# A change to a kernel

A Trainium2 kernel in raw Bass. Each change is traced through the code before it is run; then its result is given, and at the end why.

## The inputs

From the reference program:

~~~python
kernel_name = 'mk_gnn_resnorm_d4_gnn_r16_d8a6ab'
~~~

The reference program's inputs, by name, type and shape:

~~~text
x: float32 [6250, 128]
src: int32 [206250]
dst: int32 [206250]
edge_attr_50: float32 [206250, 50]
edge_type_16: int32 [206250]
edge_weight: float32 [206250]
node_type_8: int32 [6250]
L0_gnn_W: float32 [128, 128]
L0_gnn_att_src: float32 [4, 32]
L0_gnn_att_dst: float32 [4, 32]
L0_gnn_gat_bias: float32 [128]
L0_gnn_skip_W: float32 [128, 128]
L0_gnn_skip_b: float32 [128]
L0_gnn_ln_g: float32 [128]
L0_gnn_ln_b: float32 [128]
L1_gnn_Wlin: float32 [128, 128]
L1_gnn_blin: float32 [128]
L1_gnn_gamma: float32 [128]
L1_gnn_beta: float32 [128]
L1_gnn_Wg: float32 [128, 128]
L1_gnn_bg: float32 [128]
L2_gnn_type_emb: float32 [8, 128]
L2_gnn_Wk: float32 [256, 128]
L2_gnn_Wq: float32 [256, 128]
L2_gnn_Wv: float32 [256, 128]
L2_gnn_rel_scale: float32 [16, 8]
L2_gnn_Wo: float32 [128, 128]
L2_gnn_bo: float32 [128]
L2_gnn_Wskip: float32 [256, 128]
L2_gnn_gamma: float32 [128]
L2_gnn_beta: float32 [128]
L3_gnn_mlp_w1: float32 [128, 50]
L3_gnn_mlp_b1: float32 [128]
L3_gnn_mlp_w2: float32 [128, 128]
L3_gnn_mlp_b2: float32 [128]
L3_gnn_lin1_w: float32 [128, 128]
L3_gnn_lin2_w: float32 [128, 128]
L3_gnn_lin2_b: float32 [128]
L3_gnn_lin_w: float32 [128, 128]
L3_gnn_lin_b: float32 [128]
~~~

## The kernel

This version passes the check below. Parts that the changes do not touch are left out, as marked.

~~~python
from contextlib import ExitStack
import numpy as np
import concourse.bass as bass
from concourse import mybir
F32 = mybir.dt.float32
BF16 = mybir.dt.bfloat16
I32 = mybir.dt.int32
U32 = mybir.dt.uint32
ALU = mybir.AluOpType
ACT = mybir.ActivationFunctionType
AX = mybir.AxisListType
P = 128
N = 6250
E = 206250
KT = 4
SLOTS = 4
ROUND = KT * SLOTS
NR = -(-E // (P * ROUND))
T = NR * ROUND
# ... lines 20 to 25 left out
CN = CT * P
NC = -(-(N + P) // CN)
NP = NC * CN
NT = NP // P
HALF = ROUND // 2
RW = ROUND * P
PAIRS = NR // 2
RELQ = -(-NR // 4)
DEEP = 2 * SLOTS
H0, C0 = 4, 32
H2, C2 = 8, 16
# ... lines 37 to 42 left out
GW = P + Z0
KVW = 2 * P + H2
NTYPE, NREL, NG = 8, 16, 50
PIECES = 3
TY = 64 + NTYPE
BIG = 1e30
# ... lines 49 to 55 stand in the diff
    def mark(self, ins):
        ins.then_inc(self.sem, 1)
        self.n += 1
    def settle(self):
        self.engine.wait_ge(self.sem, self.base + self.n)
    def link(self, ins):
        self.mark(ins)
        self.settle()
class Arena:
    def __init__(self, tensor, lo, hi):
        self.t, self.at, self.hi = tensor, lo, hi
# ... lines 67 to 82 left out
def build(nc, a, out):
    ctx = ExitStack()
    with ctx:
# ... lines 86 to 88 left out
        def sem(name):
            layer_sems.append(nc.alloc_semaphore(name=name))
            return layer_sems[-1]
        passed = {e: nc.alloc_semaphore(name=f"passed_{e}") for e in ("sync", "gpsimd", "scalar", "vector", "tensor")}
        def met(engine, i=None):
            if isinstance(i, int):
                return
            name = {nc.sync: "sync", nc.gpsimd: "gpsimd", nc.scalar: "scalar", nc.vector: "vector", nc.tensor: "tensor"}[engine]
            engine.sem_inc(passed[name], 1)
# ... lines 98 to 101 left out
        def sems(name, n=SLOTS):
            return [sem(f"{name}{b}") for b in range(n)]
# ... lines 104 to 108 left out
        kv_d = scratch("hgt_kv_table", (NP, 2 * P))
        q_d = scratch("hgt_q_table", (NP, P))
        tab3_d = scratch("schnet_table", (NP, P))
        rel_d = scratch("relation_rows", (P, (T + ROUND) * H2))
        brk_d = scratch("segment_breaks", (2, TP * P * P))
        tbrk_d = scratch("tile_breaks", (2, TP * P))
        xT = sb("xT", [P, NP])
        xn = sb("xn", [P, NT, P])
        AC = sb("AC", [P, T * 2 * H0])
        PM = sb("PM", [P, T * H2])
        TMP = sb("TMP", [P, TW])
# ... lines 120 to 123 left out
        iota_f = sb("iota_f", [P, P])
        iota_p = sb("iota_p", [P, 1])
        ident = sb("ident", [P, P])
        ones = sb("ones", [P, P])
        padneg = sb("padneg", [P, ROUND])
        asd = sb("asd", [P, NT, 2 * H0])
        dinv = sb("dinv", [P, NT])
# ... lines 131 to 133 left out
        WB = sb("WB", [P, 5 * P])
        rows = sb("rows", [P, 3 * P])
# ... lines 136 to 142 left out
        PS = [ctx.enter_context(nc.psum_tensor(f"ps{i}", [P, 2, 512], F32)) for i in range(4)]
# ... lines 144 to 152 left out
        acc1 = AC[:, 0:NP]
        hkeep = AC[:, NP:2 * NP].rearrange("p (t f) -> p t f", f=P)
        def table_rows(d, c, width):
            return d[bass.ds(c * CN, CN), 0:width].rearrange("(t p) f -> p t f", p=P)
        def row_bc(name, n=P, parts=P):
            return a[name].partition_broadcast(parts)
# ... lines 159 to 166 left out
        A = Arena(TMP, 0, TW)
# ... lines 168 to 175 left out
        prev_i = A.take(TP * P, dtype=I32)
        next_i = A.take(TP * P, dtype=I32)
        rows_l = A.take(TP, P)
# ... lines 179 to 185 stand in the diff
        ip = A.take(1, dtype=I32)
        by_att = A.take(P)
        starts, stops = prev_i.bitcast(F32), next_i.bitcast(F32)
        A = Arena(AC, 0, T * 2 * H0)
        h_rows = A.take(NT, TAB0)
        piece, rest = A.take(NT, H0), A.take(NT, H0)
# ... lines 192 to 199 left out
        with nc.Block() as block:
# ... lines 201 to 250 left out
            def _(act):
# ... lines 252 to 257 left out
                for n in range(GROUPS):
                    tiles = slice(n * GROUP, n * GROUP + len(group_tiles(n)))
                    products = group_bank(n)[:, 0:len(group_tiles(n)) * ROW0].rearrange("p (t f) -> p t f", f=ROW0)
# ... lines 261 to 275 left out
            def _(dve):
# ... lines 277 to 284 left out
                s.mark(dve.tensor_copy(iota_f[:, :], iw))
                s.mark(dve.tensor_copy(iota_p[:, :], ip))
# ... lines 287 to 292 stand in the diff
                first_t, first_n, last_t, last_b, first_r = (marks[:, j, :] for j in range(5))
# ... lines 294 to 303 left out
                for hi in STORED:
                    left = asd[:, lo:hi, H0:2 * H0]
                    dve.wait_ge(evac, 2 * -(-hi // GROUP))
                    for j in range(PIECES):
                        kept = h_rows[:, lo:hi, P + H0:TAB0].bitcast(BF16)[:, :, j * H0:(j + 1) * H0]
                        sp_.link(dve.tensor_copy(kept, left))
                        if j < PIECES - 1:
                            sp_.link(dve.tensor_copy(piece[:, lo:hi, :], kept))
                            sp_.link(dve.tensor_tensor(rest[:, lo:hi, :], left, piece[:, lo:hi, :], ALU.subtract))
                            left = rest[:, lo:hi, :]
# ... lines 314 to 347 left out
        def newton(dve, s, r, v, w):
            s.link(dve.tensor_tensor(w, r, r, ALU.mult))
            s.link(dve.tensor_tensor(w, w, v, ALU.mult))
            s.link(dve.tensor_scalar(w, w, -0.5, 1.5, ALU.mult, ALU.add))
            s.link(dve.tensor_tensor(r, r, w, ALU.mult))
        def rstd_act(act, ln_done, vr, rs, var_ready, rstd_ready, count, extra=0):
# ... lines 354 to 357 left out
        def either(engine, program):
            narrow = engine.value_load(narrow_i[0:1, 0:1], min_val=0, max_val=1)
            with engine.If(narrow > 0):
                program(True)
            with engine.Else():
                program(False)
        def first_node(engine, tile):
            return engine.value_load(first_i[0:1, bass.ds(tile, 1)], min_val=0, max_val=N)
# ... lines 366 to 392 left out
        def onehot(dve, dst, n):
# ... lines 394 to 399 stand in the diff
        ohT_done, oh_done, msg_done, agg, acc_step = (sem("gat_dst_onehot"), sem("gat_onehot"), sem("gat_messages"), sem("gat_sums"), sem("gat_added"))
# ... lines 401 to 404 left out
        A = Arena(PM, T, T * H2)
# ... lines 406 to 413 left out
        A = Arena(TMP, 0, TW)
        by_node = A.take(2, GW)
# ... lines 416 to 742 left out
        ld, staged, mm, read, used, fs, acts, vrdy, rrdy, lnd, xt, xc = (sem("gat_end_loads"), sem("gat_end_staged"), sem("gat_end_products"),
            sem("gat_end_read"), sem("gat_end_used"), sem("gat_end_dve"), sem("gat_end_exp"), sem("gat_end_var"), sem("gat_end_rstd"),
            sem("gat_end_ln"), sem("gat_end_x_t"), sem("gat_end_x_copied"))
        A = Arena(PM, 0, T * H2)
# ... lines 747 to 768 left out
        def keep_x(act, c, banks, xt, xc):
            for j in range(PARTS):
                act.wait_ge(xt, PARTS * c + j + 1)
                met(act)
                nc.scalar.copy(xT[:, bass.ds(c * CN + j * PN, PN)], psv(banks[j], PN)).then_inc(xc, 1)
        with nc.Block() as block:
            @block.sync
            def _(sp):
                for j, n_ in enumerate(("L0_gnn_gat_bias", "L0_gnn_skip_b", "L0_gnn_ln_g", "L0_gnn_ln_b")):
                    sp.dma_start(rb[:, j, :], row_bc(n_)).then_inc(ld, 16)
                sp.wait_ge(ld, 64)
# ... lines 780 to 866 left out
        ld, staged, mm, lin, bs, bact, used, stored, row_free = (sem("gcn_loads"), sem("gcn_staged"), sem("gcn_products"), sem("gcn_linear"),
            sem("gcn_dve"), sem("gcn_act"), sem("gcn_used"), sem("gcn_stored"), sem("gcn_row_free"))
        A = Arena(TMP, 0, TW)
        ys = A.take(CN)
        hrow = A.take(CT, P)
        A = Arena(PM, 0, T * H2)
        x1 = A.take(NP)
        sq = A.take(N)
        with nc.Block() as block:
# ... lines 876 to 927 left out
            def _(dve):
# ... lines 929 to 944 left out
                with dve.Fori(0, NC) as c:
# ... lines 946 to 951 left out
                    dve.tensor_copy(hkeep[:, bass.ds(c * CT, CT), :], hrow).then_inc(used, 1)
        gath, oh_done, agg, acc_step = sems("gcn_gathered", DEEP), sem("gcn_onehot"), sem("gcn_sums"), sem("gcn_added")
        ty_ready, ty_done, rel_mm, rel_kept, rel_stored = (sem("gcn_edge_types"), sem("gcn_type_onehot"), sem("gcn_rel_product"), sem("gcn_rel_kept"),
                                                           sems("gcn_rel_stored", 2))
        rel_ld, rel_done = sem("gcn_rel_loads"), sem("gcn_rel_pieces")
# ... lines 957 to 977 stand in the diff
        with nc.Block() as block:
            @block.sync
            def _(sp):
                def load_types(i):
                    sp.dma_start(types, a["rel_row"][0, i * RW:(i + 1) * RW].partition_broadcast(KINDS)).then_inc(ty_ready, 16)
# ... lines 983 to 988 stand in the diff
                sp.dma_start(WB[:, 4 * P:5 * P], a["L2_gnn_Wo"]).then_inc(hp_ld, 16)
                sp.dma_start(emb_T, a["L2_gnn_type_emb_T"]).then_inc(hp_ld, 16)
                sp.dma_start(out_bias, a["L2_gnn_bo"].partition_broadcast(NTYPE)).then_inc(hp_ld, 16)
                sp.wait_ge(hp, 4)
                for j in range(3):
                    sp.dma_start(tyrow[32 * j:32 * j + NTYPE, :], a["type_row"][0].partition_broadcast(NTYPE)).then_inc(tr_ld, 16)
# ... lines 995 to 1000 stand in the diff
                    if n >= DEEP:
                        pool.wait_ge(agg, n - DEEP + 1 + SLOTS)
                    for k in range(KT):
                        pool.indirect_dma_start(out=g[n % DEEP][:, k, :], out_offset=None, in_=tab1_d,
                                                in_offset=bass.IndirectOffsetOnAxis(ap=src_idx[:, n * KT + k:n * KT + k + 1], axis=0)).then_inc(gath[n % DEEP], 16)
            @block.tensor
            def _(pe):
                pe.sem_inc(agg, SLOTS)
# ... lines 1009 to 1015 stand in the diff
                        for t in range(ROUND):
                            m = nc.tensor.matmul(rel_ps[par][:, t, :], oh16[:, par, t * P:(t + 1) * P], relb, start=True, stop=True)
                        m.then_inc(rel_mm, 1)
# ... lines 1019 to 1021 left out
                        for b in range(SLOTS):
# ... lines 1023 to 1025 left out
                            for k in range(KT):
# ... lines 1027 to 1029 left out
                                else:
# ... lines 1031 to 1050 stand in the diff
            @block.vector
            def _(dve):
                def edge_onehot(i, par):
                    dve.tensor_tensor(oh[:, par, :, :], iota_ps.unsqueeze(1).to_broadcast([P, ROUND, P]),
                                      over(lr[:, bass.ds(i * ROUND, ROUND)], P, ROUND, P), ALU.is_equal).then_inc(oh_done, 1)
# ... lines 1056 to 1058 left out
                def program(narrow):
                    def round_(j, i, par, last):
                        if not last:
                            dve.wait_ge(rel_mm, i + 1)
                            edge_types(i + 1, 1 - par)
# ... lines 1064 to 1080 stand in the diff
                        s.link(dve.tensor_scalar(above[:, j:j + 1], iota_p[0:KINDS, :], float((j + 1) * NREL), -1.0, ALU.is_ge, ALU.mult))
                    s.link(dve.scalar_tensor_tensor(kind, above[:, 0:1], float(NREL), iota_p[0:KINDS, :], ALU.mult, ALU.add))
                    s.mark(dve.scalar_tensor_tensor(rel_iota, above[:, 1:2], float(NREL), kind, ALU.mult, ALU.add))
# ... lines 1084 to 1090 left out
                def type_rows():
# ... lines 1092 to 1098 left out
                    for j in range(3):
                        part_ = T8b[32 * j:32 * j + NTYPE, :]
                        s.link(dve.tensor_copy(part_, t8))
                        if j < 2:
                            s.link(dve.tensor_copy(t8b, part_))
# ... lines 1104 to 1109 stand in the diff
                dve.sem_inc(hp, 1)
                dve.wait_ge(hp, 4)
                dve.memset(acc1, 0.0).then_inc(acc_step, 1)
                dve.tensor_copy(iota_ps, iota_f[:, :]).then_inc(acc_step, 1)
                dve.wait_ge(acc_step, 2)
                dve.sem_inc(acc_step, 6)
                rel_pieces()
# ... lines 1117 to 1317 stand in the diff
        ohT_done, oh_done, msg_done, agg, acc_step, scored = (sem("hgt_dst_onehot"), sem("hgt_onehot"), sem("hgt_messages"), sem("hgt_sums"), sem("hgt_added"),
# ... lines 1319 to 1329 left out
        A = Arena(PM, 0, T * H2)
# ... lines 1331 to 1333 left out
        A = Arena(TMP, 0, TW)
# ... lines 1335 to 1337 left out
        by_node = A.take(2, KVW - P)
        relw = A.take(2, 4, ROUND, H2)
# ... lines 1340 to 1631 left out
        var_ready, rstd_ln, rstd_ready = [[sem(f"hgt_end_{k}{j}") for j in range(2)] for k in ("var", "rstd_ln", "rstd")]
        y_ready, elu_ln, elu_ready, scaled, normed = (sem("hgt_end_y"), sem("hgt_end_relu"), sem("hgt_end_exp"), sem("hgt_end_scaled"), sem("hgt_end_x"))
        x_t, x_copied, row_mm, row_copied, stored = (sem("hgt_end_x_t"), sem("hgt_end_x_copied"), sem("sch_products"), sem("sch_copied"), sem("sch_stored"))
        bt, fs, cd, cs = sem("sch_bias"), sem("hgt_end_dve"), sem("sch_cutoff"), sem("sch_sin")
        A = Arena(TMP, 0, TW)
# ... lines 1637 to 1639 left out
        st = A.take(NT, 6)
# ... lines 1641 to 1647 left out
        reference = ref_b[:, (NR - 1) % 2, 0:1]
# ... lines 1649 to 1658 stand in the diff
                sp.dma_start(cw, a["w_et"]).then_inc(w_ld, 16)
                for n in range(GROUPS4):
                    sp.wait_ge(row_copied, n + 1)
                    sp.dma_start(tab3_d[columns_of(n), :].rearrange("(t p) f -> p t f", p=P), y[:, nodes_of(n), :]).then_inc(stored, 16)
                sp.wait_ge(stored, 16 * GROUPS4)
# ... lines 1664 to 1675 left out
            def _(pe):
                for k in range(4):
                    at, ps = sums_t(k)
# ... lines 1679 to 1698 left out
                def turn_x(n):
                    pe.wait_ge(normed, tiles_of(n)[-1] + 1)
                    if n >= 2:
                        pe.wait_ge(x_copied, n - 1)
                    for k, t_ in enumerate(tiles_of(n)):
                        m = nc.tensor.transpose(group_ps(n % 2, n)[:, k, :], xn[:, t_, :], ident[:, :])
                    m.then_inc(x_t, 1)
# ... lines 1706 to 1731 left out
                def rstds(j, k):
                    at = span_of(BATCHES[j])
                    act.wait_ge(var_ready[k], j + 1)
                    nc.scalar.activation(w["rstd"][:, at], w["var"][:, at], ACT.Ln).then_inc(rstd_ln[k], 1)
                    act.wait_ge(rstd_ln[k], j + 1)
                    nc.scalar.activation(w["rstd"][:, at], w["rstd"][:, at], ACT.Exp, scale=-0.5).then_inc(rstd_ready[k], 1)
                def exps(j):
                    for n in range(*BATCHES[j]):
                        act.wait_ge(y_ready, n + 1)
                        nc.scalar.activation(t[:, nodes_of(n), :], y[:, nodes_of(n), :], ACT.Relu, scale=-1.0).then_inc(elu_ln, 1)
                    for n in range(*BATCHES[j]):
                        act.wait_ge(elu_ln, n + 1)
                        nc.scalar.activation(t[:, nodes_of(n), :], t[:, nodes_of(n), :], ACT.Exp, scale=-1.0).then_inc(elu_ready, 1)
                def norm(j):
                    act.wait_ge(scaled, j + 1)
                    for t_ in tiles_in(BATCHES[j]):
                        nc.scalar.activation(xn[:, t_, :], t[:, t_, :], ACT.Identity, scale=w["rstd"][:, t_:t_ + 1], bias=w["shift"][:, t_:t_ + 1]).then_inc(normed, 1)
                def keep_x(n):
                    act.wait_ge(x_t, n + 1)
                    nc.scalar.copy(skip[:, nodes_of(n), :], group_ps(n % 2, n)).then_inc(x_copied, 1)
# ... lines 1752 to 1754 left out
                def finish(lo, hi):
                    keep_x(lo)
                    for n in range(lo, hi):
                        if n + 1 < hi:
                            keep_x(n + 1)
                        keep_rows(n)
# ... lines 1761 to 1830 left out
                    s.link(dve.tensor_scalar(w["shift"][:, at], w["mean2"][:, at], 0.5, None, ALU.mult))
                    for t_ in tiles_in(BATCHES[j]):
                        s.mark(dve.scalar_tensor_tensor(y[:, t_, :], t[:, t_, :], w["shift"][:, t_:t_ + 1], gamma, ALU.subtract, ALU.mult))
# ... lines 1834 to 1836 left out
                            m = dve.scalar_tensor_tensor(y[:, t_, :], y[:, t_, :], w["rstd"][:, t_:t_ + 1], beta, ALU.mult, ALU.add)
# ... lines 1838 to 1855 left out
                def scales(j):
                    dve.wait_ge(rstd_ready[1], j + 1)
                    scale_and_shift(dve, s, w, span_of(BATCHES[j]))
                    dve.sem_inc(scaled, 1)
# ... lines 1860 to 1889 left out
        z_mm, sp_act, sp_done, w_mm, msg_done, oh_done, agg, acc_step, softs = (sem("sch_z"), sem("sch_log"), sem("sch_softplus"), sem("sch_filters"),
            sem("sch_messages"), sem("sch_onehot"), sem("sch_sums"), sem("sch_added"), sem("sch_act"))
        A = Arena(PM, 0, T * H2)
# ... lines 1893 to 1897 left out
        A = Arena(TMP, after_cw, TW)
# ... lines 1899 to 1905 left out
            def _(sp):
                def load_attr(i):
                    sp.dma_start(attr[:, i % 2, :], a["attrT"][:, i * RW:(i + 1) * RW]).then_inc(attr_ready[i % 2], 16)
                for i in range(2):
                    load_attr(i)
                for i in range(NR - 2):
                    sp.wait_ge(z_mm, (i + 1) * SLOTS)
                    load_attr(i + 2)
# ... lines 1914 to 2012 left out
        ld, mm, used, fs, acts, vrdy, rrdy, lnd, z_act, st = (sem("sch_end_loads"), sem("sch_end_products"), sem("sch_end_used"), sem("sch_end_dve"),
            sem("sch_end_soft"), sem("sch_end_var"), sem("sch_end_rstd"), sem("sch_end_ln"), sem("sch_end_log"), sem("sch_end_stored"))
        A = Arena(TMP, 0, TW)
# ... lines 2016 to 2023 left out
            def _(sp):
                sp.dma_start(lb, row_bc("L3_gnn_lin_b")).then_inc(ld, 16)
                with sp.Fori(0, NC) as c:
                    sp.wait_ge(used, c + 1)
                    met(sp)
                    sp.dma_start(table_rows(out, c, P), xn[:, bass.ds(c * CT, CT), :]).then_inc(st, 16)
                sp.wait_ge(st, 16 * NC)
# ... lines 2031 to 2080 left out
    def edges(v, fill, shift=0):
# ... lines 2082 to 2118 left out
~~~

## The check

Each version is built for the chip and then run in the instruction-level simulator with its race detector on. The run must end, and the outputs must be finite and agree with the reference within bounds. A version can fail by a data race, a semaphore race, a deadlock, NaN or inf, wrong values, a read of memory that it has not written, or a refusal by the build. The simulator fills memory that was never written with NaN and refuses most reads of bytes that still belong to an earlier tile. The race detector takes semaphore waits and drains, with what follows from them, as order. Queue order serves between TensorE's matmuls and transposes, except in the row-tile case below; on another engine it does not order a compute instruction's write after an earlier compute instruction's read, whatever the distance. It also counts as data races, when nothing orders them, two engines on one PSUM bank and 32-partition quadrant, reads included; two matmuls from different row tiles of one tiling mode into one bank and quadrant; and two Pool instructions in which different Q7 cores both read or both write the same 16 partitions, the cores being counted from each operand's start partition. A wait on an engine's compute instruction covers its earlier compute instructions. Most reads of SBUF or PSUM bytes last written under another tensor's name are refused, padding included.

## Change 1, to the kernel above

~~~diff
--- before.py
+++ after.py
@@ -49,7 +49,8 @@
 LN_EPS, BN_EPS, SM_EPS = 1e-5, 1e-5, 1e-16
 LN2 = float(np.log(2.0))
 SP_CAP = 20.0
-TW = 5658
+TW = 5660
+PACE, LAG = 62, 60
 class Steps:
     def __init__(self, engine, sem, base=0):
         self.engine, self.sem, self.base, self.n = engine, sem, base, 0
@@ -179,7 +180,7 @@
         marks = A.take(5, TP, dtype=I32)
         bounds = A.take(2 * NR, dtype=I32)
         span = A.take(NR)
-        nar, away = A.take(1), A.take(1)
+        nar, away, ahead = A.take(1), A.take(1), A.take(1)
         base = A.take(TP)
         any_brk = A.take(2, TP)
         iw = A.take(P, dtype=I32)
@@ -287,6 +288,9 @@
                 s.link(dve.tensor_tensor(span, bounds[:, NR:2 * NR], bounds[:, 0:NR], ALU.subtract))
                 s.link(dve.tensor_reduce(nar, span, AX.X, ALU.max))
                 s.link(dve.tensor_scalar(nar, nar, float(P), None, ALU.is_lt))
+                s.link(dve.scalar_tensor_tensor(span, iota_f[:, 0:NR], -float(PACE), bounds[:, 0:NR], ALU.mult, ALU.add))
+                s.link(dve.tensor_reduce(ahead, span, AX.X, ALU.min))
+                s.link(dve.scalar_tensor_tensor(nar, ahead, -float(LAG), nar, ALU.is_ge, ALU.mult))
                 s.mark(dve.tensor_copy(narrow_i[:, :], nar[0:1, :]))
                 s.mark(dve.tensor_scalar(away, nar, -1.0, None, ALU.mult))
                 dve.wait_ge(ld_marks, 16)
@@ -394,6 +398,42 @@
             return dve.tensor_tensor(
                 dst, iota_f[:, :].unsqueeze(1).to_broadcast([P, KT, P]),
                 over(lr[:, bass.ds(n * KT, KT)], P, KT, P), ALU.is_equal)
+        GROUPS4 = -(-NT // KT)
+        BATCHES = ((0, 4), (4, 8), (8, GROUPS4))
+        def tiles_of(n):
+            return range(n * KT, min((n + 1) * KT, NT))
+        def tiles_in(batch):
+            return range(batch[0] * KT, min(batch[1] * KT, NT))
+        def span_of(batch):
+            return slice(batch[0] * KT, min(batch[1] * KT, NT))
+        def group_ps(bank, n):
+            return PS[bank // 2][:, bank % 2, 0:len(tiles_of(n)) * P].rearrange("p (k f) -> p k f", f=P)
+        def variance(dve, s, st, w, at):
+            me, mo = st[:, at, 1], st[:, at, 4]
+            s.mark(dve.tensor_tensor(w["diff"][:, at], me, mo, ALU.subtract))
+            s.mark(dve.scalar_tensor_tensor(w["var"][:, at], st[:, at, 2], P * LN_EPS, st[:, at, 5], ALU.add, ALU.add))
+            s.mark(dve.tensor_tensor(w["mean2"][:, at], me, mo, ALU.add))
+            s.settle()
+            s.link(dve.scalar_tensor_tensor(w["diff"][:, at], w["diff"][:, at], 0.25, w["diff"][:, at], ALU.mult, ALU.mult))
+            s.link(dve.scalar_tensor_tensor(w["var"][:, at], w["var"][:, at], 1.0 / P, w["diff"][:, at], ALU.mult, ALU.add))
+        def scale_and_shift(dve, s, w, at):
+            newton(dve, s, w["rstd"][:, at], w["var"][:, at], w["diff"][:, at])
+            s.link(dve.scalar_tensor_tensor(w["shift"][:, at], w["mean2"][:, at], -0.5, w["rstd"][:, at], ALU.mult, ALU.mult))
+        def nodes_of(n):
+            return slice(tiles_of(n)[0], tiles_of(n)[-1] + 1)
+        def columns_of(n):
+            return slice(tiles_of(n)[0] * P, (tiles_of(n)[-1] + 1) * P)
+        def first_round(u):
+            r = -(-(KT * P * (u + 1) + LAG) // PACE) + 1
+            return r if r < NR else None
+        def due(i, stages):
+            return [(u, i - first_round(u)) for u in range(GROUPS4) if first_round(u) is not None and 0 <= i - first_round(u) < stages]
+        def left_over(narrow, stages):
+            if not narrow:
+                return [(u, k) for u in range(GROUPS4) for k in range(stages)]
+            begun = [u for u in range(GROUPS4) if first_round(u) is not None]
+            rest = [(u, k) for u in begun for k in range(stages) if first_round(u) + k >= NR]
+            return rest + [(u, k) for k in range(stages) for u in range(len(begun), GROUPS4)]
         g_ready = [sems(f"gat_gathered{par}_") for par in range(2)]
         tile_brk_ready = sem("gat_tile_breaks")
         lr_ready, ad_ready, brk_ready = sem("gat_local_dst"), sems("gat_dst_rows", 2), sems("gat_breaks", 2)
@@ -957,21 +997,50 @@
         A = Arena(TMP, 0, TW)
         oh = A.take(2, ROUND, P)
         g = [A.take(KT, P) for _ in range(3)]
-        A = Arena(xT, 0, NP)
         KINDS = PIECES * NREL
+        A = Arena(PM, 0, T * H2)
+        g += [A.take(KT, P) for _ in range(DEEP - 3)]
+        oh8b = A.take(NP, parts=TY, dtype=BF16)
         types = A.take(RW, parts=KINDS, dtype=I32)
         oh16 = A.take(2, RW, parts=KINDS, dtype=BF16)
         rel, relf, relb = A.take(H2, parts=KINDS), A.take(H2, parts=KINDS), A.take(H2, parts=KINDS, dtype=BF16)
         above, kind = A.take(2, parts=KINDS), A.take(1, parts=KINDS)
         relw = A.take(2, 4, ROUND, H2)
-        t8, t8b = A.take(4 * P, parts=NTYPE), A.take(4 * P, parts=NTYPE)
-        A = Arena(PM, 0, 2560)
-        g += [A.take(KT, P) for _ in range(DEEP - 3)]
+        kvq = PM[:, A.at:A.at + KT * 3 * P].rearrange("p (k f) -> p k f", f=3 * P)
+        t8, t8b = PM[0:NTYPE, A.at:A.at + 4 * P], PM[0:NTYPE, A.at + 4 * P:A.at + 8 * P]
+        A = Arena(PM, A.at + KT * 3 * P, T * H2)
+        st = A.take(NT, 6)
+        bg = A.take(P)
+        A = Arena(rows, P, 3 * P)
+        w = {k: A.take(NT) for k in ("diff", "var", "mean2", "rstd", "shift")}
+        mx, nmx, sums, lse = (asd[:, :, :].rearrange("p t h -> p (t h)")[:, j * NT:(j + 1) * NT] for j in range(4))
+        skip = xT[:, :].rearrange("p (t f) -> p t f", f=P)
         hp_ld, tr_ld, hp_mm, hp = sem("hgt_prep_loads"), sem("hgt_prep_type_rows"), sem("hgt_prep_type"), sem("hgt_prep_dve")
+        end_ld, acc_t, x_read, top_ready, logs, end_var, end_ln, end_rstd, end_scaled = (sem("gcn_end_loads"), sem("gcn_end_acc_t"),
+            sem("gcn_end_acc_read"), sem("gcn_end_max"), sem("gcn_end_logs"), sem("gcn_end_var"), sem("gcn_end_ln"), sem("gcn_end_rstd"), sem("gcn_end_scaled"))
+        end_x, x_t, x_copied, kvq_mm, kvq_copied, stored, end_dve = (sem("gcn_end_x"), sem("gcn_end_x_t"), sem("gcn_end_x_copied"), sem("hgt_products"),
+            sem("hgt_copied"), sem("hgt_stored"), sem("gcn_end_dve"))
         emb_T, out_bias = cols[:, 0:NTYPE], rows[0:NTYPE, 0:P]
         T8b = WA[0:TY, 0:2 * P].bitcast(BF16)
-        tyrow = PM[0:TY, 2560:2560 + NP].bitcast(I32)
-        oh8b = PM[0:TY, 2560 + NP:2560 + NP + NP // 2].bitcast(BF16)
+        tyrow = xT[0:TY, 0:NP].bitcast(I32)
+        STAGES = 8
+        TAIL = sum(first_round(u) is not None for u in range(GROUPS4))
+        bank_x, bank_y, bank_z = PS[0][:, 1, :], PS[1][:, 1, :], PS[3][:, 0, :]
+        def by_tiles(bank, u):
+            return bank[:, 0:len(tiles_of(u)) * P].rearrange("p (k f) -> p k f", f=P)
+        def staging(u):
+            return kvq if u < GROUPS4 - 1 else TMP[:, RW:RW + KT * 3 * P].rearrange("p (k f) -> p k f", f=3 * P)
+        def rest(narrow):
+            left = left_over(narrow, STAGES)
+            if not narrow:
+                return left
+            return [(u, k) for u, k in left if u < TAIL or k < 5] + [(u, k) for u in range(TAIL, GROUPS4) for k in range(5, STAGES)]
+        by_node = AC[:, 0:NP].rearrange("p (t f) -> p t f", f=P)
+        TYPE_STEPS = 17
+        def begun(u, narrow):
+            return min(u, TAIL) if narrow else u
+        def turned_by(u, narrow):
+            return GROUPS4 if narrow and u >= TAIL else u + 1
         type_of = cols[0:TY, NTYPE:NTYPE + 1]
         iota_ps, rel_iota = PS[3][:, 1, 0:P], PS[3][0:KINDS, 1, P:P + 1]
         rel_ps = [PS[2][:, j, 0:ROUND * H2].rearrange("p (t h) -> p t h", h=H2) for j in range(2)]
@@ -983,6 +1052,7 @@
                 for j in range(PIECES):
                     sp.dma_start(rel[j * NREL:(j + 1) * NREL, :], a["L2_gnn_rel_scale"]).then_inc(rel_ld, 16)
                 load_types(0)
+                sp.dma_start(bg, row_bc("L1_gnn_bg")).then_inc(end_ld, 16)
                 for j, n_ in enumerate(("L2_gnn_Wk", "L2_gnn_Wv", "L2_gnn_Wq", "L2_gnn_Wskip")):
                     sp.dma_start(WB[:, j * P:(j + 1) * P], a[n_][0:P, :]).then_inc(hp_ld, 16)
                     sp.dma_start(typ[:, j * P:(j + 1) * P], a[n_][P:2 * P, :]).then_inc(hp_ld, 16)
@@ -995,6 +1065,7 @@
                 for i in range(NR - 1):
                     sp.wait_ge(ty_done, i + 1)
                     load_types(i + 1)
+                sp.wait_ge(end_ld, 16)
             @block.gpsimd
             def _(pool):
                 for n in range(NR * SLOTS):
@@ -1009,7 +1080,47 @@
                 pe.wait_ge(hp_ld, 176)
                 nc.tensor.matmul(PS[3][0:NTYPE, 0, :], emb_T, typ[:, 0:4 * P], start=True, stop=True).then_inc(hp_mm, 1)
                 def program(narrow):
+                    def product(u, j):
+                        t_ = tiles_of(u)[j]
+                        bank = (bank_x, bank_z, bank_y, bank_z)[j]
+                        if t_ >= 2:
+                            pe.wait_ge(kvq_copied, 2 * (t_ - 1))
+                        if j == 0:
+                            pe.wait_ge(x_copied, u + 1)
+                            pe.wait_ge(x_read, turned_by(u, narrow))
+                        if j == 2:
+                            pe.wait_ge(x_copied, turned_by(u, narrow))
+                        if t_ == 0:
+                            pe.wait_ge(hp, TYPE_STEPS)
+                        nc.tensor.matmul(bank, AC[:, NP + t_ * P:NP + (t_ + 1) * P], WB[:, 0:4 * P], start=True, stop=False, skip_group_check=True)
+                        nc.tensor.matmul(bank, oh8b[:, t_ * P:(t_ + 1) * P], T8b, start=False, stop=True, skip_group_check=True).then_inc(kvq_mm, 1)
+                    def unit(u, k):
+                        if k == 0:
+                            r = first_round(u)
+                            pe.wait_ge(acc_step, r + 7 if narrow and r is not None else NR + 8 if narrow else T + 8)
+                            if u:
+                                pe.wait_ge(x_read, u)
+                                pe.wait_ge(kvq_copied, 2 * KT * begun(u, narrow))
+                            for j, t_ in enumerate(tiles_of(u)):
+                                m = nc.tensor.transpose(by_tiles(bank_x, u)[:, j, :], AC[:, t_ * P:(t_ + 1) * P], ident[:, :])
+                            m.then_inc(acc_t, 1)
+                        if k == 4:
+                            pe.wait_ge(end_x, tiles_of(u)[-1] + 1)
+                            if u:
+                                pe.wait_ge(x_copied, u)
+                                pe.wait_ge(kvq_copied, 2 * KT * begun(u, narrow))
+                            for j, t_ in enumerate(tiles_of(u)):
+                                m = nc.tensor.transpose(by_tiles(bank_y, u)[:, j, :], xn[:, t_, :], ident[:, :])
+                            m.then_inc(x_t, 1)
+                        if k == 5:
+                            for j in range(min(3, len(tiles_of(u)))):
+                                product(u, j)
+                        if k == 6 and len(tiles_of(u)) == KT:
+                            product(u, 3)
                     def round_(j, i, par, last):
+                        if narrow:
+                            for u, k in due(i, STAGES):
+                                unit(u, k)
                         pe.wait_ge(ty_done, i + 1)
                         pe.wait_ge(rel_kept, i + 1)
                         met(pe, i)
@@ -1031,20 +1142,67 @@
                                     m = nc.tensor.matmul(PS[b % 2][:, 0, k * P:(k + 1) * P], row_, o, start=True, stop=True)
                             m.then_inc(agg, 1)
                     rounds(pe, round_, narrow)
+                    for u, k in rest(narrow):
+                        unit(u, k)
                 either(pe, program)
             @block.scalar
             def _(act):
                 act.sem_inc(rel_kept, 2)
-                for q in range(RELQ):
-                    rounds_ = range(4 * q, min(4 * q + 4, NR))
-                    if q >= 2:
-                        act.wait_ge(rel_stored[q % 2], 16 * (q // 2))
-                    for i in rounds_:
-                        act.wait_ge(rel_mm, i + 2)
-                        nc.scalar.copy(relw[:, q % 2, i % 4, :, :], rel_ps[i % 2]).then_inc(rel_kept, 1)
-                    act.wait_ge(rel_kept, rounds_[-1] + 3)
-                    act.dma_start(rel_d[:, rounds_[0] * ROUND * H2:(rounds_[-1] + 1) * ROUND * H2],
-                                  relw[:, q % 2, 0:len(rounds_), :, :].rearrange("p r t h -> p (r t h)")).then_inc(rel_stored[q % 2], 16)
+                def program(narrow):
+                    def unit(u, k):
+                        at = nodes_of(u)
+                        if k == 1:
+                            act.wait_ge(top_ready, u + 1)
+                            for t_ in tiles_of(u):
+                                m = nc.scalar.activation(hkeep[:, t_, :], by_node[:, t_, :], ACT.Exp, bias=nmx[:, t_:t_ + 1], accum_out=sums[:, t_:t_ + 1])
+                            m.then_inc(logs, 1)
+                            act.wait_ge(logs, 2 * u + 1)
+                            nc.scalar.activation(sums[:, at], sums[:, at], ACT.Ln).then_inc(logs, 1)
+                        if k == 2:
+                            act.wait_ge(end_var, u + 1)
+                            nc.scalar.activation(w["rstd"][:, at], w["var"][:, at], ACT.Ln).then_inc(end_ln, 1)
+                            act.wait_ge(end_ln, u + 1)
+                            nc.scalar.activation(w["rstd"][:, at], w["rstd"][:, at], ACT.Exp, scale=-0.5).then_inc(end_rstd, 1)
+                        if k == 3:
+                            act.wait_ge(end_scaled, u + 1)
+                            for t_ in tiles_of(u):
+                                nc.scalar.activation(xn[:, t_, :], by_node[:, t_, :], ACT.Identity, scale=w["rstd"][:, t_:t_ + 1],
+                                                     bias=w["shift"][:, t_:t_ + 1]).then_inc(end_x, 1)
+                        if k == 4:
+                            act.wait_ge(x_t, u + 1)
+                            nc.scalar.copy(hkeep[:, at, :], by_tiles(bank_y, u)).then_inc(x_copied, 1)
+                        if k in (5, 6):
+                            for j, t_ in enumerate(tiles_of(u)):
+                                if (j == 3) != (k == 6):
+                                    continue
+                                if j == 0 and 0 < u < GROUPS4 - 1:
+                                    act.wait_ge(stored, 32 * u)
+                                bank = (bank_x, bank_z, bank_y, bank_z)[j]
+                                act.wait_ge(kvq_mm, t_ + 1)
+                                nc.scalar.copy(staging(u)[:, j, :], bank[:, 0:3 * P]).then_inc(kvq_copied, 1)
+                                nc.scalar.copy(skip[:, t_, :], bank[:, 3 * P:4 * P]).then_inc(kvq_copied, 1)
+                        if k == 7:
+                            act.wait_ge(kvq_copied, 2 * at.stop)
+                            rows_ = staging(u)[:, 0:len(tiles_of(u)), :]
+                            act.dma_start(kv_d[columns_of(u), :].rearrange("(t p) f -> p t f", p=P), rows_[:, :, 0:2 * P]).then_inc(stored, 16)
+                            act.dma_start(q_d[columns_of(u), :].rearrange("(t p) f -> p t f", p=P), rows_[:, :, 2 * P:3 * P]).then_inc(stored, 16)
+                    for q in range(RELQ):
+                        rounds_ = range(4 * q, min(4 * q + 4, NR))
+                        if q >= 2:
+                            act.wait_ge(rel_stored[q % 2], 16 * (q // 2))
+                        for i in rounds_:
+                            act.wait_ge(rel_mm, i + 2)
+                            nc.scalar.copy(relw[:, q % 2, i % 4, :, :], rel_ps[i % 2]).then_inc(rel_kept, 1)
+                            if narrow:
+                                for u, k in due(i, STAGES):
+                                    unit(u, k)
+                        act.wait_ge(rel_kept, rounds_[-1] + 3)
+                        act.dma_start(rel_d[:, rounds_[0] * ROUND * H2:(rounds_[-1] + 1) * ROUND * H2],
+                                      relw[:, q % 2, 0:len(rounds_), :, :].rearrange("p r t h -> p (r t h)")).then_inc(rel_stored[q % 2], 16)
+                    for u, k in rest(narrow):
+                        unit(u, k)
+                either(act, program)
+                act.wait_ge(stored, 32 * GROUPS4)
                 act.dma_start(rel_d[:, T * H2:(T + ROUND) * H2], ones[:, 0:ROUND * H2]).then_inc(rel_stored[RELQ % 2], 16)
                 for j in range(2):
                     act.wait_ge(rel_stored[j], 16 * len(range(j, RELQ + 1, 2)))
@@ -1064,17 +1222,52 @@
                             dve.wait_ge(agg, (i + 1) * SLOTS)
                             edge_onehot(i + 1, 1 - par)
                         if narrow:
-                            w = AC[:, bass.ds(first_node(dve, i * ROUND), P)]
+                            at = AC[:, bass.ds(first_node(dve, i * ROUND), P)]
                             dve.wait_ge(agg, (i + 2) * SLOTS)
                             dve.wait_ge(acc_step, i + 8)
-                            dve.tensor_tensor(w, w, PS[par][:, 0, 0:P], ALU.add).then_inc(acc_step, 1)
+                            dve.tensor_tensor(at, at, PS[par][:, 0, 0:P], ALU.add).then_inc(acc_step, 1)
+                            for u, k in due(i, STAGES):
+                                unit(u, k)
                         else:
                             for b in range(SLOTS):
                                 accumulate(dve, acc_step, agg, SLOTS, i, b, narrow, lambda first: AC[:, bass.ds(first, P)],
                                            lambda bank, c: PS[bank][:, 0, c:c + P])
+                    def unit(u, k):
+                        at = nodes_of(u)
+                        t = by_node[:, at, :]
+                        if k == 0:
+                            dve.wait_ge(acc_t, u + 1)
+                            e.link(dve.tensor_tensor(t, by_tiles(bank_x, u), hkeep[:, at, :], ALU.add))
+                            dve.sem_inc(x_read, 1)
+                            if u == 0:
+                                dve.wait_ge(end_ld, 16)
+                            for t_ in tiles_of(u):
+                                e.mark(dve.scalar_tensor_tensor(by_node[:, t_, :], by_node[:, t_, :], dinv[:, t_:t_ + 1], bg, ALU.mult, ALU.add))
+                            e.settle()
+                            e.link(dve.tensor_reduce(mx[:, at], t, AX.X, ALU.max))
+                            e.link(dve.tensor_scalar(nmx[:, at], mx[:, at], -1.0, None, ALU.mult))
+                            dve.sem_inc(top_ready, 1)
+                        if k == 1:
+                            dve.wait_ge(logs, 2 * u + 2)
+                            e.link(dve.tensor_tensor(lse[:, at], sums[:, at], mx[:, at], ALU.add))
+                            for t_ in tiles_of(u):
+                                e.mark(dve.scalar_tensor_tensor(by_node[:, t_, :], by_node[:, t_, :], lse[:, t_:t_ + 1], xn[:, t_, :], ALU.subtract, ALU.add))
+                            e.settle()
+                            for t_ in tiles_of(u):
+                                e.mark(dve.bn_stats(out=st[:, t_, :], in_=by_node[:, t_, :]))
+                            e.settle()
+                            variance(dve, e, st, w, at)
+                            dve.sem_inc(end_var, 1)
+                        if k == 2:
+                            dve.wait_ge(end_rstd, u + 1)
+                            scale_and_shift(dve, e, w, at)
+                            dve.sem_inc(end_scaled, 1)
+                    e = Steps(dve, end_dve)
                     edge_types(0, 0)
                     edge_onehot(0, 0)
                     rounds(dve, round_, narrow)
+                    for u, k in rest(narrow):
+                        unit(u, k)
                 def rel_pieces():
                     s = Steps(dve, rel_done)
                     for j in range(2):
@@ -1104,6 +1297,7 @@
                             s.link(dve.tensor_tensor(t8, t8, t8b, ALU.subtract))
                     dve.wait_ge(tr_ld, 48)
                     s.link(dve.tensor_scalar(oh8b, tyrow, type_of, None, ALU.is_equal))
+                    assert 4 + s.n == TYPE_STEPS, s.n
                 dve.memset(tyrow, 0).then_inc(hp, 1)
                 dve.memset(type_of, -1.0).then_inc(hp, 1)
                 dve.memset(T8b, 0.0).then_inc(hp, 1)
@@ -1117,201 +1311,6 @@
                 dve.sem_inc(rel_mm, 1)
                 type_rows()
                 either(dve, program)
-        GROUPS4 = -(-NT // KT)
-        BATCHES = ((0, 4), (4, 8), (8, GROUPS4))
-        def tiles_of(n):
-            return range(n * KT, min((n + 1) * KT, NT))
-        def tiles_in(batch):
-            return range(batch[0] * KT, min(batch[1] * KT, NT))
-        def span_of(batch):
-            return slice(batch[0] * KT, min(batch[1] * KT, NT))
-        def group_ps(bank, n):
-            return PS[bank // 2][:, bank % 2, 0:len(tiles_of(n)) * P].rearrange("p (k f) -> p k f", f=P)
-        def variance(dve, s, st, w, at):
-            me, mo = st[:, at, 1], st[:, at, 4]
-            s.mark(dve.tensor_tensor(w["diff"][:, at], me, mo, ALU.subtract))
-            s.mark(dve.scalar_tensor_tensor(w["var"][:, at], st[:, at, 2], P * LN_EPS, st[:, at, 5], ALU.add, ALU.add))
-            s.mark(dve.tensor_tensor(w["mean2"][:, at], me, mo, ALU.add))
-            s.settle()
-            s.link(dve.scalar_tensor_tensor(w["diff"][:, at], w["diff"][:, at], 0.25, w["diff"][:, at], ALU.mult, ALU.mult))
-            s.link(dve.scalar_tensor_tensor(w["var"][:, at], w["var"][:, at], 1.0 / P, w["diff"][:, at], ALU.mult, ALU.add))
-        def scale_and_shift(dve, s, w, at):
-            newton(dve, s, w["rstd"][:, at], w["var"][:, at], w["diff"][:, at])
-            s.link(dve.scalar_tensor_tensor(w["shift"][:, at], w["mean2"][:, at], -0.5, w["rstd"][:, at], ALU.mult, ALU.mult))
-        ld, acc_t, t_read, top_ready, logs, lse_ready, var_ready, rstd_ready, rstd_ln, scaled = (
-            sem("gcn_end_loads"), sem("gcn_end_acc_t"), sem("gcn_end_acc_read"), sem("gcn_end_max"), sem("gcn_end_logs"), sem("gcn_end_exps"),
-            sem("gcn_end_var"), sem("gcn_end_rstd"), sem("gcn_end_rstd_ln"), sem("gcn_end_scaled"))
-        normed, x_t, x_copied, kvq_mm, ev_act, ev_dve, stored, fs = (sem("gcn_end_x"), sem("gcn_end_x_t"), sem("gcn_end_x_copied"), sem("hgt_products"),
-            sem("hgt_copied_act"), sem("hgt_copied_dve"), sems("hgt_stored", 3), sem("gcn_end_dve"))
-        A = Arena(TMP, 0, TW)
-        kvq = A.take(3, KT, 3 * P)
-        st = A.take(NT, 6)
-        w = {k: A.take(NT) for k in ("diff", "var", "mean2", "rstd", "shift")}
-        mx, nmx, sums, lse = A.take(NT), A.take(NT), A.take(NT), A.take(NT)
-        bg = A.take(P)
-        t = PM[:, 0:NP].rearrange("p (t f) -> p t f", f=P)
-        junk = acc1.rearrange("p (t f) -> p t f", f=P)
-        skip = xT[:, :].rearrange("p (t f) -> p t f", f=P)
-        def by_act(n):
-            return n < BATCHES[0][1] * KT or n % 2 == 0
-        ACT_TILES = [n for n in range(NT) if by_act(n)]
-        DVE_TILES = [n for n in range(NT) if not by_act(n)]
-        def copied(engine, upto):
-            acts, dves = sum(n < upto for n in ACT_TILES), sum(n < upto for n in DVE_TILES)
-            if acts:
-                engine.wait_ge(ev_act, 2 * acts)
-            if dves:
-                engine.wait_ge(ev_dve, 2 * dves)
-        with nc.Block() as block:
-            @block.sync
-            def _(sp):
-                sp.dma_start(bg, row_bc("L1_gnn_bg")).then_inc(ld, 16)
-                for n in range(GROUPS4):
-                    lo, hi = tiles_of(n)[0], tiles_of(n)[-1] + 1
-                    copied(sp, hi)
-                    met(sp)
-                    rows_ = kvq[:, n % 3, 0:hi - lo, :]
-                    sp.dma_start(kv_d[lo * P:hi * P, :].rearrange("(t p) f -> p t f", p=P), rows_[:, :, 0:2 * P]).then_inc(stored[n % 3], 16)
-                    sp.dma_start(q_d[lo * P:hi * P, :].rearrange("(t p) f -> p t f", p=P), rows_[:, :, 2 * P:3 * P]).then_inc(stored[n % 3], 16)
-                for j in range(3):
-                    sp.wait_ge(stored[j], 32 * len(range(j, GROUPS4, 3)))
-                sp.wait_ge(ld, 16)
-            @block.tensor
-            def _(pe):
-                def turn_sums(batch):
-                    for n in range(*batch):
-                        if n >= 2:
-                            pe.wait_ge(t_read, n - 1)
-                        for k, t_ in enumerate(tiles_of(n)):
-                            m = nc.tensor.transpose(group_ps(n % 2, n)[:, k, :], AC[:, t_ * P:(t_ + 1) * P], ident[:, :])
-                        m.then_inc(acc_t, 1)
-                def turn_x(n):
-                    pe.wait_ge(normed, tiles_of(n)[-1] + 1)
-                    if n >= 2:
-                        pe.wait_ge(x_copied, n - 1)
-                    for k, t_ in enumerate(tiles_of(n)):
-                        m = nc.tensor.transpose(group_ps(2 + n % 2, n)[:, k, :], xn[:, t_, :], ident[:, :])
-                    m.then_inc(x_t, 1)
-                def products(n):
-                    pe.wait_ge(x_copied, n + 1)
-                    for t_ in tiles_of(n):
-                        if t_ >= 4:
-                            copied(pe, t_ - 3)
-                        ps = PS[2 + t_ % 4 // 2][:, t_ % 2, :]
-                        nc.tensor.matmul(ps, xT[:, t_ * P:(t_ + 1) * P], WB[:, 0:4 * P], start=True, stop=False, skip_group_check=True)
-                        nc.tensor.matmul(ps, oh8b[:, t_ * P:(t_ + 1) * P], T8b, start=False, stop=True, skip_group_check=True).then_inc(kvq_mm, 1)
-                for batch in BATCHES:
-                    turn_sums(batch)
-                for lo, hi in BATCHES:
-                    turn_x(lo)
-                    for n in range(lo, hi):
-                        if n + 1 < hi:
-                            turn_x(n + 1)
-                        products(n)
-            @block.scalar
-            def _(act):
-                def exps(j):
-                    act.wait_ge(top_ready, j + 1)
-                    for t_ in tiles_in(BATCHES[j]):
-                        m = nc.scalar.activation(junk[:, t_, :], t[:, t_, :], ACT.Exp, bias=nmx[:, t_:t_ + 1], accum_out=sums[:, t_:t_ + 1])
-                    m.then_inc(logs, 1)
-                    act.wait_ge(logs, 2 * j + 1)
-                    at = span_of(BATCHES[j])
-                    nc.scalar.activation(sums[:, at], sums[:, at], ACT.Ln).then_inc(logs, 1)
-                def rstds(j):
-                    at = span_of(BATCHES[j])
-                    act.wait_ge(var_ready, j + 1)
-                    nc.scalar.activation(w["rstd"][:, at], w["var"][:, at], ACT.Ln).then_inc(rstd_ln, 1)
-                    act.wait_ge(rstd_ln, j + 1)
-                    nc.scalar.activation(w["rstd"][:, at], w["rstd"][:, at], ACT.Exp, scale=-0.5).then_inc(rstd_ready, 1)
-                def norm(j):
-                    act.wait_ge(scaled, j + 1)
-                    for t_ in tiles_in(BATCHES[j]):
-                        nc.scalar.activation(xn[:, t_, :], t[:, t_, :], ACT.Identity, scale=w["rstd"][:, t_:t_ + 1], bias=w["shift"][:, t_:t_ + 1]).then_inc(normed, 1)
-                def keep_x(n):
-                    act.wait_ge(x_t, n + 1)
-                    lo, hi = tiles_of(n)[0] * P, (tiles_of(n)[-1] + 1) * P
-                    nc.scalar.copy(xT[:, lo:hi].rearrange("p (k f) -> p k f", f=P), group_ps(2 + n % 2, n)).then_inc(x_copied, 1)
-                def copies(n):
-                    for t_ in tiles_of(n):
-                        if by_act(t_):
-                            if t_ == tiles_of(n)[0] and n >= 3:
-                                act.wait_ge(stored[n % 3], 32 * (n // 3))
-                            act.wait_ge(kvq_mm, t_ + 1)
-                            nc.scalar.copy(kvq[:, n % 3, t_ % KT, :], PS[2 + t_ % 4 // 2][:, t_ % 2, 0:3 * P]).then_inc(ev_act, 1)
-                            nc.scalar.copy(skip[:, t_, :], PS[2 + t_ % 4 // 2][:, t_ % 2, 3 * P:4 * P]).then_inc(ev_act, 1)
-                def finish(lo, hi):
-                    keep_x(lo)
-                    for n in range(lo, hi):
-                        if n + 1 < hi:
-                            keep_x(n + 1)
-                        copies(n)
-                exps(0)
-                exps(1)
-                rstds(0)
-                norm(0)
-                finish(*BATCHES[0])
-                exps(2)
-                rstds(1)
-                norm(1)
-                finish(*BATCHES[1])
-                rstds(2)
-                norm(2)
-                finish(*BATCHES[2])
-            @block.vector
-            def _(dve):
-                s = Steps(dve, fs)
-                def logits(j):
-                    for n in range(*BATCHES[j]):
-                        at = slice(tiles_of(n)[0], tiles_of(n)[-1] + 1)
-                        dve.wait_ge(acc_t, n + 1)
-                        s.link(dve.tensor_tensor(t[:, at, :], group_ps(n % 2, n), hkeep[:, at, :], ALU.add))
-                        dve.sem_inc(t_read, 1)
-                        for t_ in tiles_of(n):
-                            s.mark(dve.scalar_tensor_tensor(t[:, t_, :], t[:, t_, :], dinv[:, t_:t_ + 1], bg, ALU.mult, ALU.add))
-                        s.settle()
-                        s.mark(dve.tensor_reduce(mx[:, at], t[:, at, :], AX.X, ALU.max))
-                    s.settle()
-                    at = span_of(BATCHES[j])
-                    s.link(dve.tensor_scalar(nmx[:, at], mx[:, at], -1.0, None, ALU.mult))
-                    dve.sem_inc(top_ready, 1)
-                def residual(j):
-                    at = span_of(BATCHES[j])
-                    dve.wait_ge(logs, 2 * j + 2)
-                    s.link(dve.tensor_tensor(lse[:, at], sums[:, at], mx[:, at], ALU.add))
-                    for t_ in tiles_in(BATCHES[j]):
-                        s.mark(dve.scalar_tensor_tensor(t[:, t_, :], t[:, t_, :], lse[:, t_:t_ + 1], xn[:, t_, :], ALU.subtract, ALU.add))
-                    s.settle()
-                    for t_ in tiles_in(BATCHES[j]):
-                        s.mark(dve.bn_stats(out=st[:, t_, :], in_=t[:, t_, :]))
-                    s.settle()
-                    variance(dve, s, st, w, at)
-                    dve.sem_inc(var_ready, 1)
-                def scales(j):
-                    dve.wait_ge(rstd_ready, j + 1)
-                    scale_and_shift(dve, s, w, span_of(BATCHES[j]))
-                    dve.sem_inc(scaled, 1)
-                def copies(j):
-                    for t_ in tiles_in(BATCHES[j]):
-                        if not by_act(t_):
-                            n = t_ // KT
-                            if t_ % KT == 1 and n >= 3:
-                                dve.wait_ge(stored[n % 3], 32 * (n // 3))
-                            dve.wait_ge(kvq_mm, t_ + 1)
-                            dve.tensor_copy(kvq[:, n % 3, t_ % KT, :], PS[2 + t_ % 4 // 2][:, t_ % 2, 0:3 * P]).then_inc(ev_dve, 1)
-                            dve.tensor_copy(skip[:, t_, :], PS[2 + t_ % 4 // 2][:, t_ % 2, 3 * P:4 * P]).then_inc(ev_dve, 1)
-                dve.wait_ge(ld, 16)
-                logits(0)
-                logits(1)
-                residual(0)
-                logits(2)
-                scales(0)
-                residual(1)
-                scales(1)
-                residual(2)
-                copies(1)
-                scales(2)
-                copies(2)
         layer_ends()
         g_ready = [sems(f"hgt_gathered{par}_") for par in range(2)]
         lr_ready, q_ready, rel_ready = sems("hgt_local_dst", 2), sems("hgt_q_rows", 2), sems("hgt_rel_rows", 2)
@@ -1649,10 +1648,6 @@
         def sums_t(k):
             lo, hi = k * ZB, min(k * ZB + ZB, NT)
             return slice(lo, hi), PS[k // 2][:, k % 2, 0:(hi - lo) * ZW].rearrange("p (t z) -> p t z", z=ZW)
-        def nodes_of(n):
-            return slice(tiles_of(n)[0], tiles_of(n)[-1] + 1)
-        def columns_of(n):
-            return slice(tiles_of(n)[0] * P, (tiles_of(n)[-1] + 1) * P)
         with nc.Block() as block:
             @block.sync
             def _(sp):
~~~

### Trace

1. Hunks in order.
   - TW becomes 5660, and PACE=62 and LAG=60 are added.
   - `ahead` is added, with three DVE steps that tighten `nar`.
   - The group helpers, `variance` and `scale_and_shift` move earlier, and `first_round`, `due` and `left_over` are new.
   - GCN edge block buffers: five of the eight `g` buffers, `oh8b`, `types`, `oh16`, `relw`, `kvq`, `st` and `bg` go to PM. `w` goes to `rows`, `mx`..`lse` to `asd`, `tyrow` to xT. New PSUM names are `bank_x`=PS[0] bank 1, `bank_y`=PS[1] bank 1, `bank_z`=PS[3] bank 0.
   - SP loads `bg`. PE, ACT and DVE gain `unit(u, k)`, spread over the rounds when narrow and run after them otherwise.
   - An assert pins TYPE_STEPS to 17.
   - The separate GCN end block is removed with its semaphores. `nodes_of` and `columns_of` are moved.

2. Sizes. NR = ceil(206250/2048) = 101 and T = 1616. CT is left out; NP is at least 6378, and NT=50 (NP=6400) is assumed for the PM sum. PM holds T*H2 = 12928 words. The sum is 2560 (`g`) + 3200 (`oh8b`) + 2048 + 2048 + 20 + 3 + 1024 + 1536 (`kvq`) + 300 + 128 = 12867, which fits under that NP. In TMP, 4096 + 1536 = 5632, below 5660. In `rows`, 5*50 = 250 of 256.

3. Is the narrow test sound? It requires bounds[i] >= 62i - 60 for every round. A unit needs columns below 512(u+1) to be final. Rounds from ceil((512(u+1)+60)/62) on start at or above that column, and `first_round` is that value plus one. PE waits `acc_step >= r + 7`. The base is 8 (2 + 6), so r + 7 means rounds 0..r-2 are added. Round r-1 onward cannot touch the unit's columns, so the test matches the wait.

4. Which path runs? Sorted destinations give 33 edges per node on average, or about 62.06 nodes per round. A few nodes of drift stays inside LAG=60, and a span near 62 is below 128. If the edges have that shape, the narrow branch is taken. The data generator is not printed.

5. first_round: u=0: ceil(572/62)+1 = 11. u=1: 19. u=2: 27. u=3: 2108/62 = 34 exactly, so 35. u=10: 93. u=11: 102, so None. The starts are at least 8 rounds apart and STAGES=8, so at most one unit stage falls in a round. TAIL=11.

6. Are the buffer handovers ordered? `t8`/`t8b` lie under `kvq`, and `tyrow` under `skip`. ACT writes both only after `kvq_mm`, which follows PE's `wait_ge(hp, TYPE_STEPS)` for tile 0. That value is reached when `oh8b` has been written and `tyrow` read. `type_rows` is partly left out; the assert fixes its count, and the printed part accounts for 8 of 13 steps.

7. `hkeep` is read by DVE in k=0. ACT's Exp overwrites it after `top_ready`, which follows a settled chain. ACT's copy in k=4 comes after `logs` was waited on ACT itself. `by_node` overwrites AC only after `acc_t`, so PE's transposes have read it.

8. PSUM reuse. For k=0, `x_read >= u` and `kvq_copied >= 8u` free `bank_x`. For k=4, `x_copied >= u` and the same count free `bank_y`. Tile t waits `kvq_copied >= 2(t-1)`, which covers tiles up to t-2, so `bank_z` (j=1 and j=3) is free when rewritten. No bank conflict is found.

9. Can every stage be reached in order? Three engines interleave units with rounds at different places. PE runs the unit first in round i, before `pe.wait_ge(ty_done, i + 1)` and before the relation matmuls with `m.then_inc(rel_mm, 1)`. ACT runs `act.wait_ge(rel_mm, i + 2)`, then the copy, then its units due at i. DVE runs units after its add.

10. The count of `rel_mm` starts at 1, from `dve.sem_inc(rel_mm, 1)`. PE's round i brings it to i+2. DVE's wait of i+1 before `edge_types(i + 1, ...)` agrees with that base. So ACT's units of round i cannot start before PE has issued and finished its relation matmuls of the same round i.

11. Stages for u=0.
    - k=0, i=11: PE needs `acc_step >= 18`, which is rounds 0..9 added; this is met. DVE then takes `acc_t`.
    - k=1, i=12: ACT needs `top_ready` from DVE round 11, and DVE needs `logs`. PE's round 12 has no unit work, so ACT passes `rel_mm >= 14`. This closes.
    - k=2 and k=3, i=13 and 14: `end_rstd`, `end_scaled` and `end_x` follow in the same manner.
    - k=4, i=15: PE needs `end_x >= 4`, given by ACT in its round 14. ACT's round 15 then needs PE's round 15, which completes after the transposes. `x_copied` becomes 1.

12. k=5, i=16. PE runs `for j in range(min(3, len(tiles_of(u))))`, so products 0, 1 and 2.
    - j=0, t=0: `x_copied >= 1`, `x_read >= 1` and `hp >= 17` are all met. `kvq_mm` becomes 1.
    - j=1, t=1: no count wait. `kvq_mm` becomes 2.
    - j=2, t=2: `if t_ >= 2: pe.wait_ge(kvq_copied, 2 * (t_ - 1))` asks for 2, so both copies of tile 0 must have completed.

13. Who raises `kvq_copied`? Only ACT's `if k in (5, 6)` branch does, and tile 0 belongs to k=5. In the narrow branch ACT reaches (0, 5) after `act.wait_ge(rel_mm, 18)` at i=16. PE has completed rounds 0..15, so `rel_mm` is 17. Round 16's relation matmuls stand behind PE's blocked wait.

14. Does anything else raise either semaphore? `kvq_copied` is new here and gets no initial `sem_inc`, unlike `rel_kept` (2) and `agg` (SLOTS). `rel_mm` gets one increment per PE round and the single DVE one. The tile 2 product writes `bank_y`, which tile 0's copy does not use, but the wait on the count holds regardless. PE and ACT therefore wait on each other, DVE stalls on `agg`, and Pool stalls once its eight buffers are ahead.

15. The wide branch has no such cycle. There PE and ACT both run units after all rounds, and ACT's k=5 copies follow `kvq_mm` tile by tile. The narrow tail (u=11, 12) is also free of it, and its banks are covered by `turned_by` = 13 and `begun` = 11. The body of `rounds` is left out. The cycle needs only that PE handles round 16 in the printed order.

16. Forecast: once the narrow branch is taken, the wait cycle at round 16 is certain on every schedule. PE waits for `kvq_copied` 2 and ACT waits for `rel_mm` 18. No race or stale read is met earlier. The only escape is input that takes the wide branch, which step 4 makes unlikely.

Verdict before the run: it deadlocks (chance of passing: 5 in 100).

### Result

The version deadlocked.

~~~text
DeadlockException: Deadlock detected!
simulate(): machine quiescent with 16 timeline(s) still parked — deadlock:
  core 0 I-29648: parked on SemWait { wait: SyncWait { sync_type: semaphore, id: 126, ant_name: Some("gcn_type_onehot"), wait_mode: sem_ge_imm, wait_value: Some(19), wait_reg: None }, receive_overhead_ns: 0 }
  core 0 I-30744: parked on SemWait { wait: SyncWait { sync_type: semaphore, id: 123, ant_name: Some("gcn_sums"), wait_mode: sem_ge_imm, wait_value: Some(69), wait_reg: None }, receive_overhead_ns: 8 }
  core 0 I-35732: parked on SemWait { wait: SyncWait { sync_type: semaphore, id: 150, ant_name: Some("hgt_copied"), wait_mode: sem_ge_imm, wait_value: Some(2), wait_reg: None }, receive_overhead_ns: 12 }
  core 0 I-40110: parked on SemWait { wait: SyncWait { sync_type: semaphore, id: 127, ant_name: Some("gcn_rel_product"), wait_mode: sem_ge_imm, wait_value: Some(18), wait_reg: None }, receive_overhead_ns: 8 }
[cut]
~~~

## Trying a fix

Steps 12 to 14 found this fault. In the message, PE is parked on `hgt_copied` 2 and ACT on `gcn_rel_product` 18; `gcn_type_onehot` 19 and `gcn_sums` 69 are consequences. ACT must copy tile 0 before it waits for PE's round 16 relation product.

~~~diff
--- before.py
+++ after.py
@@ -1192,9 +1192,9 @@
                             act.wait_ge(rel_stored[q % 2], 16 * (q // 2))
                         for i in rounds_:
-                            act.wait_ge(rel_mm, i + 2)
-                            nc.scalar.copy(relw[:, q % 2, i % 4, :, :], rel_ps[i % 2]).then_inc(rel_kept, 1)
                             if narrow:
                                 for u, k in due(i, STAGES):
                                     unit(u, k)
+                            act.wait_ge(rel_mm, i + 2)
+                            nc.scalar.copy(relw[:, q % 2, i % 4, :, :], rel_ps[i % 2]).then_inc(rel_kept, 1)
                         act.wait_ge(rel_kept, rounds_[-1] + 3)
                         act.dma_start(rel_d[:, rounds_[0] * ROUND * H2:(rounds_[-1] + 1) * ROUND * H2],
~~~

ACT now takes its unit before the relation wait, as PE does, so tile 0's copies release product 2. Stages 1 to 3 need only DVE's preceding round, whose PE work needs relation copies ACT has already made. Stage 4 follows PE's transposes at the start of the same round. No wait or buffer changes. The remaining risk is a later race or wrong value that the deadlock hid, partly in left-out lines. Chance of passing: 80 in 100.

The patched version passed the check.

The run confirms that the deadlock is gone; the patched version was not run on a chip. The patch cures the fault: ACT's due units no longer stand behind the same round's relation wait. It gives up the earlier place of the relation copy, which now follows the unit. "ACT must copy tile 0 before it waits" is true of this program order only; PE could instead issue product 2 after round 16's relation matmuls.

## Why change 1 failed

A wait on an in-order engine holds back everything behind it, so a wait can be met only by an increment that does not itself depend on something queued behind that wait. The rule comes from the code's order and counts. Before the change the products and their copies stood in a separate block after the edge rounds, with no relation wait between them. A chip run taking this branch would hang too: the Trainium skill's page on debugging hangs lists unsatisfiable semaphore waits as a cause (not run).

The trace in hindsight. The forecast was right. Steps 12 and 13 decided it and hold, as does step 10's count of i + 2. Step 5's starts recompute (11, 19, 27, 35, 93, None).

Step 4 inferred the branch from averages, since the data generator is not printed; the parked waits settle that the narrow branch ran. Step 14's Pool stall agrees with the message. Step 2 assumed NT = 50, step 6 counted 8 of 13 steps with lines left out, and step 15 rested on the unprinted body of `rounds`. The pass of the patched version, which changes only ACT's order, agrees with the trace's finding of no race or stale read, but does not prove each of those steps by itself.

To carry over. When work is interleaved into rounds on several in-order engines, check each wait that the added units bring: the increment that meets it must not depend, through any engine, on something that the waiting engine issues behind that wait. Here it came from another engine's unit of the same round, which stood behind a wait for the waiting engine's later work.
